# A change to a kernel

A Trainium2 kernel in raw Bass. Each change is traced through the code before it is run; then its result is given, and at the end why.

## The inputs

From the reference program:

~~~python
kernel_name = 'mk_macaron_d2_jaxref_r8_7617b0'
~~~

The reference program's inputs, by name, type and shape:

~~~text
L0_attn_x: float32 [4, 1024, 256]
L0_attn_wq: float32 [256, 256]
L0_attn_wk: float32 [256, 256]
L0_attn_wv: float32 [256, 256]
L0_attn_wo: float32 [256, 256]
L0_ffn_wq_gate: int32 [704, 256]
L0_ffn_s_gate: float32 [704]
L0_ffn_wq_up: int32 [704, 256]
L0_ffn_s_up: float32 [704]
L0_ffn_wq_down: int32 [256, 704]
L0_ffn_s_down: float32 [256]
L1_attn_W_qkv: float32 [256, 768]
L1_attn_W_o: float32 [256, 256]
L1_ffn_w_norm: float32 [256]
L1_ffn_w_router: float32 [256, 32]
L1_ffn_w_gate: float32 [32, 256, 176]
L1_ffn_w_up: float32 [32, 256, 176]
L1_ffn_w_down: float32 [32, 176, 256]
L1_ffn_sw_gate: float32 [256, 704]
L1_ffn_sw_up: float32 [256, 704]
L1_ffn_sw_down: float32 [704, 256]
L1_ffn_w_shared_gate: float32 [256, 1]
~~~

## The kernel

This version passes the check below. Parts that the changes do not touch are left out, as marked.

~~~python
import itertools
from contextlib import ExitStack
import concourse.bass as bass
from concourse import mybir
import numpy as np
F32 = mybir.dt.float32
BF16 = mybir.dt.bfloat16
F16 = mybir.dt.float16
I32 = mybir.dt.int32
U32 = mybir.dt.uint32
ALU = mybir.AluOpType
ACT = mybir.ActivationFunctionType
AX = mybir.AxisListType
P = 128
B, T, D = 4, 1024, 256
NTOK = B * T
NT = NTOK // P
TPB = T // P
KC = D // P
# ... lines 20 to 25 stand in the diff
CT = 4
NCH = NT // CT
CW = CT * P
SUMS = 16
TRASH = P
ZERO_POINT = 128.0
# ... lines 32 to 37 left out
START = 1
CONST = {}
_at = 0
for _name, _w in (("ident", P), ("tri", P), ("mask_qk", P), ("mask_kq", P), ("expert", NE),
                  ("iota", P), ("token_hi", NT), ("token_lo", NT), ("spare", 1), ("rows", NH * T // 2), ("turns", 2 * T)):
# ... lines 43 to 46 left out
def hid(j):
    return min(P, FF - j * P)
def constants():
# ... lines 50 to 59 left out
    token = p[:, None] + P * np.arange(NT)[None, :]
# ... lines 61 to 66 left out
    for _ in range(3):
        part = (rest.view(np.uint32) & np.uint32(0xFFFF0000)).view(np.float32)
        parts.append(part)
        rest = rest - part
    rows = np.ones((P, NH, T), np.float32)
    rows[0:6] = np.stack(parts + parts, 0)[:, :, None]
    rows[6:9] = np.repeat(P * (np.arange(TPB) - TPB // 2), P)
    rows[9:12] = np.tile(p, TPB)
# ... lines 75 to 85 left out
class Core:
    def __init__(self, nc, ctx, dram):
        self.nc, self.dram, self.sems = nc, dram, []
        def sb(name, shape, dt=F32):
            return ctx.enter_context(nc.sbuf_tensor(name, shape, dt))
        self.x = sb("x", [P, NT, D])
        self.mv = sb("mv", [P, NT, 2])
        self.rstd = sb("rstd", [P, NT])
        self.consts = sb("consts", [P, NKEPT])
        self.ident_b = sb("ident_b", [P, P], BF16)
# ... lines 96 to 111 stand in the diff
        self.nc.all_engine_barrier()
        self.sems = []
    def want_root(self):
        self.nc.scalar.activation(self.rooted[:], self.eps[:, 0:1], ACT.Sqrt)
    def const(self, name):
        lo, hi = CONST[name]
        return self.consts[:, lo:hi]
def scope(core, ctx, start=START):
    nc = core.nc
    def sb(name, shape, dt=F32):
        return ctx.enter_context(nc.sbuf_tensor(name, shape, dt))
    def ps(name, shape, dt=F32):
        return ctx.enter_context(nc.psum_tensor(name, shape, dt))
    def sem(name, start=start):
        semaphore = nc.alloc_semaphore(name=name)
        if start:
            nc.sync.sem_inc(semaphore, start)
        core.sems.append(semaphore)
        return semaphore
    return sb, ps, sem
def prepare_phase(core):
    nc, dram = core.nc, core.dram
    with ExitStack() as ctx:
        sb, ps, sem = scope(core, ctx)
        qg = sb("p_qg", [P, FB, D], I32)
        qu = sb("p_qu", [P, FB, D], I32)
        qd = sb("p_qd", [P, KC, FF], I32)
        sg = sb("p_sg", [P, FB])
        su = sb("p_su", [P, FB])
        wn = sb("p_wn", [P, 4, KC, D])
        fg = sb("p_fg", [P, FB, D])
        fu = sb("p_fu", [P, FB, D])
        fd = sb("p_fd", [P, KC, FF])
        bn = sb("p_bn", [P, NT, 6])
        srows = sb("p_rows", [P, 3, FF])
        prod = sb("p_prod", [P, FF])
# ... lines 148 to 163 stand in the diff
        nq = len(jobs)
        for w in range(4):
            dst = core.wqkvT if w < 3 else core.woT
            off = w * D if w < 3 else 0
            for kc in range(KC):
                for m in range(KC):
                    jobs.append((wn[:, w, m, kc * P:(kc + 1) * P], P, P,
                                 dst[:, kc, off + m * P:off + (m + 1) * P]))
        assert len(jobs) % 4 == 0
        nc.all_engine_barrier()
        with nc.Block() as block:
# ... lines 175 to 189 stand in the diff
                for s, b in (("L0_ffn_s_gate", sg), ("L0_ffn_s_up", su)):
                    v = dram[s].rearrange("(f a) -> f a", a=1)
                    pool.dma_start(b[:, 0:FB - 1].rearrange("p (j a) -> p j a", a=1),
                                   v[0:full].rearrange("(j p) a -> p j a", p=P)).then_inc(s_in, 16)
# ... lines 194 to 200 stand in the diff
                    act.wait_ge(turned, START + n + 1)
                    for i in range(4):
# ... lines 203 to 237 stand in the diff
                nc.vector.tensor_reduce(ends[:, 1:2], prod[:], AX.X, ALU.min).then_inc(scaled, 1)
                dve.wait_ge(scaled, START + 4)
                nc.vector.scalar_tensor_tensor(out=top[:], in0=ends[:, 1:2], scalar=-1.0, in1=ends[:, 0:1],
                                               op0=ALU.mult, op1=ALU.max).then_inc(scaled, 1)
                dve.wait_ge(scaled, START + 5)
                nc.vector.tensor_scalar(top[:], top[:], 1e-30, None, ALU.max).then_inc(scaled, 1)
                dve.wait_ge(scaled, START + 6)
                nc.vector.reciprocal(inv[:], top[:]).then_inc(scaled, 1)
                dve.wait_ge(scaled, START + 7)
# ... lines 247 to 252 stand in the diff
            @block.tensor
            def _(pe):
# ... lines 255 to 261 stand in the diff
                        k = n - 4
                        pe.wait_ge(stat if k % 2 == 0 else kept, START + k // 2 + 1)
                    for i in range(4):
                        src, rows, cols, _ = jobs[4 * n + i]
                        last = nc.tensor.transpose(tp[n % 4][0:cols, i, 0:rows], src, core.const("ident")[0:rows, 0:rows])
                    last.then_inc(turned, 1)
def ffn0_phase(core, tag):
    nc = core.nc
    with ExitStack() as ctx:
        sb, ps, sem = scope(core, ctx)
        xn = sb(tag + "xn", [P, CT, D])
        xh = sb(tag + "xh", [P, 2, KC, CW], F16)
        xl = sb(tag + "xl", [P, 2, KC, CW], F16)
        silu = sb(tag + "silu", [P, 2, CW])
        silu2 = sb(tag + "silu2", [P, 2, CW])
        silu2_s = sem(tag + "silu2")
        hT = sb(tag + "hT", [P, 2, CW])
        hh = sb(tag + "hh", [P, 2, FB, CW], F16)
        hl = sb(tag + "hl", [P, 2, FB, CW], F16)
        out = sb(tag + "out", [P, 2, D])
        hh_ready, hl_ready, out_s = sem(tag + "hh_s"), sem(tag + "hl_s"), sem(tag + "out_s")
        bn = sb(tag + "bn", [P, CT, 6])
# ... lines 284 to 287 left out
        meaned = sem(tag + "meaned")
        tp = ps(tag + "tp", [P, 2, KC, 2 * P])
        gate = ps(tag + "gate", [P, 2, CW])
        up = ps(tag + "up", [P, 2, CW])
        down = ps(tag + "down", [P, 2, 512])
        root, scales = sem(tag + "root"), sem(tag + "scales")
        normed, turned, xh_ready, xT_ready = (sem(tag + n) for n in ("normed", "turned", "xh_ready", "xT_ready"))
        gu_ready, silu_ready, h_ready = sem(tag + "gu"), sem(tag + "silu_s"), sem(tag + "h")
        down_ready, x_done, stats = sem(tag + "down_s"), sem(tag + "x_done"), sem(tag + "stats")
        ident = core.const("ident")
        nc.all_engine_barrier()
        with nc.Block() as block:
# ... lines 300 to 307 left out
            def _(pe):
                def turn(c):
                    for i in range(CT):
                        pe.wait_ge(normed, START + c * CT + i + 1)
                        if i % 2 == 0:
                            if not (isinstance(c, int) and c == 0):
                                pe.wait_ge(xT_ready, START + (c - 1) * 2 + i // 2 + 1)
                        for k in range(KC):
                            last = nc.tensor.transpose(tp[:, i // 2, k, (i % 2) * P:(i % 2 + 1) * P],
# ... lines 317 to 331 stand in the diff
                    if i == 0:
                        pe.wait_ge(hl_ready, START + c * FB + FB)
                    pe.wait_ge(out_s, START + c * CT + max(i - 1, 0))
                    for j in range(FB):
                        r = hid(j)
                        for part in (hh, hl):
                            last = nc.tensor.matmul(down[:, i % 2, 0:D], part[0:r, s, j, i * P:(i + 1) * P], core.cdT[0:r, j, :],
                                                    start=(j == 0 and part is hh), stop=(j == FB - 1 and part is hl))
# ... lines 340 to 352 left out
            def _(pool):
# ... lines 354 to 357 left out
                def chunk(c, s, ahead):
                    for j in range(FB):
                        if 1 <= j <= CT and not (isinstance(c, int) and c == 0):
                            add(c - 1, j - 1)
                        r = hid(j)
                        pool.wait_ge(hh_ready, START + c * FB + j + 1)
                        nc.gpsimd.tensor_tensor(hl[0:r, s, j, :], hT[0:r, j % 2, :], hh[0:r, s, j, :], ALU.subtract).then_inc(hl_ready, 1)
# ... lines 365 to 368 left out
            def _(act):
# ... lines 370 to 374 left out
                def upper_part(c, s, j):
                    r = hid(j)
                    act.wait_ge(h_ready, START + c * FB + j + 1)
                    nc.scalar.activation(hh[0:r, s, j, :], hT[0:r, j % 2, :], ACT.Copy).then_inc(hh_ready, 1)
                def tanh(c, j):
                    r = hid(j)
                    act.wait_ge(gu_ready, START + c * FB + j + 1)
                    if j or not (isinstance(c, int) and c == 0):
                        act.wait_ge(h_ready, START + c * FB + j - 1)
                    nc.scalar.activation(silu[0:r, j % 2, :], gate[0:r, j % 2, :], ACT.Tanh,
# ... lines 385 to 395 left out
                core.want_root()
            @block.vector
            def _(dve):
# ... lines 399 to 401 left out
                nc.vector.tensor_scalar(core.rstd[:], core.rstd[:], LIFT, None, ALU.mult).then_inc(scales, 1)
                dve.wait_ge(scales, START + 2)
                def means(c):
# ... lines 405 to 410 left out
                    nc.vector.tensor_scalar(mean[:], mean[:], 1.0 / D, None, ALU.mult).then_inc(meaned, 1)
                def normalise(c, i):
# ... lines 413 to 417 left out
                    nc.vector.tensor_scalar(xn[:, i, :], at(core.x, t), mean[:, i:i + 1],
                                            col(core.rstd, t), ALU.subtract, ALU.mult).then_inc(normed, 1)
                def hidden(c, j):
                    r = hid(j)
                    dve.wait_ge(silu_ready, START + c * FB + j + 1)
                    nc.vector.scalar_tensor_tensor(out=silu2[0:r, j % 2, :], in0=silu[0:r, j % 2, :], scalar=1.0,
                                                   in1=gate[0:r, j % 2, :], op0=ALU.add, op1=ALU.mult).then_inc(silu2_s, 1)
                    dve.wait_ge(silu2_s, START + c * FB + j + 1)
# ... lines 426 to 432 stand in the diff
                        cols = slice(b * 2 * P, (b + 1) * 2 * P)
                        nc.vector.tensor_tensor(xl[:, s, :, cols], tp[:, b], xh[:, s, :, cols], ALU.subtract).then_inc(xT_ready, 1)
                def residual(c, i):
                    t = c * CT + i
                    dve.wait_ge(down_ready, START + t + 1)
                    dve.wait_ge(x_done, START + c * CT + max(i - 1, 0))
                    nc.vector.tensor_tensor(out[:, i % 2, :], down[:, i % 2, 0:D], core.oscale[:], ALU.mult).then_inc(out_s, 1)
                def statistics(c, i):
                    dve.wait_ge(scales, START + 1)
                    dve.wait_ge(x_done, START + c * CT + i + 1)
                    nc.vector.bn_stats(bn[:, i, :], at(core.x, c * CT + i)).then_inc(stats, 1)
                def aggregate(c):
                    dve.wait_ge(stats, START + c * (CT + 1) + CT)
                    nc.vector.memset(carrier[:], 0.0)
                    for i in range(CT):
                        last = nc.vector.bn_aggr(mv4[:, i, :], bn[:, i, :])
# ... lines 449 to 451 left out
                def chunk(c, s, ahead):
                    for j in range(FB):
                        hidden(c, j)
                        before = not (isinstance(c, int) and c == 0)
                        if 1 <= j <= CT and before:
                            residual(c - 1, j - 1)
                            if j > 1:
                                statistics(c - 1, j - 2)
# ... lines 460 to 466 left out
                    if before:
                        statistics(c - 1, CT - 1)
# ... lines 469 to 482 left out
def mixture_phase(core, tag, load, final):
    nc, dram = core.nc, core.dram
    START = 0
# ... lines 486 to 494 left out
    acc = dram["acc"]
# ... lines 496 to 506 left out
    def acc_bank(n):
        return 0 if FIRST <= n <= LAST else n % 2
# ... lines 509 to 512 left out
    with ExitStack() as ctx:
        sb, ps, sem = scope(core, ctx, START)
        xn = sb(tag + "xn", [P, 2, RT, XW])
        xT = sb(tag + "xT", [P, KC, NTOK])
        silu = sb(tag + "silu", [P, 2, CW])
        silu2 = sb(tag + "silu2", [P, 2, CW])
        hT = sb(tag + "hT", [P, 2, FB, CW])
        wn = sb(tag + "wn", [P, KC])
        wr = sb(tag + "wr", [P, KC, NR])
        both = sb(tag + "both", [P, NT])
        keep = sb(tag + "keep", [P, NT])
# ... lines 524 to 540 left out
        before_ = sb(tag + "before", [P, RT + 1, NE], BF16)
        pos = sb(tag + "pos", [P, RT, TOPK])
        vals = sb(tag + "vals", [P, NT, VALS], BF16)
# ... lines 544 to 557 left out
        bn = sb(tag + "bn", [P, TPB, 6])
        back_in = xn[:].rearrange("p s i d -> p (s i d)")[:, 0:ROWS * CT * D].rearrange("p (q i d) -> p q i d", q=ROWS, i=CT)
        bank = ps(tag + "bank", [P, 8, 512])
        logits = bank[:, 5, 0:RT * NR].rearrange("p (i e) -> p i e", i=RT)
        ranks = bank[:, 5, 0:RT * NE].rearrange("p (i e) -> p i e", i=RT)
        table = bank[:, 7, 0:VALS * NE].rearrange("p (v e) -> p v e", v=VALS)
        e_dn, e_ht, e_gu, e_tp = bank[:, 5, 0:D], bank[0:EH, 1, 0:D], bank[:, 6, 0:2 * EF], bank[:, 7, 0:D]
        names = ("w_in s_in zeroed root1 root2 scales setup cleared normed turned xT_kept logit_s lg_kept shifted exp_s gated route "
                 "masked ranked ranks_used pos_s chosen marked spotted tabled index_s gu silu_s silu2_s h_s down_s scaled x_done "
                 "e_turned xgT_s e_gu_s e_silu_s e_silu2_s e_h_s h_turned hT_s dn_s y_s posted finished stats aggregated sent")
        (w_in, s_in, zeroed, root1, root2, scales, setup, cleared, normed, turned, xT_kept, logit_s, lg_kept, shifted, exp_s, gated, route,
         masked, ranked, ranks_used, pos_s, chosen, marked, spotted, tabled, index_s, gu_ready, silu_ready, silu2_s, h_ready, down_ready, scaled,
         x_done, e_turned, xgT_s, e_gu_s, e_silu_s, e_silu2_s, e_h_s, h_turned, hT_s, dn_s, y_s, posted, finished, stats, aggregated,
         sent) = (sem(tag + n) for n in names.split())
        xn_sent = [sem(f"{tag}xn_sent{s}") for s in range(2)]
        back = [sem(f"{tag}back{s}") for s in range(ROWS)]
        w_slot = [sem(f"{tag}w_slot{s}") for s in range(DEEP)]
        gathered = [sem(f"{tag}gathered{s}", 0) for s in range(XG)]
        added = sem(tag + "added", 0)
        ident = core.const("ident")
        nc.all_engine_barrier()
        with nc.Block() as block:
            @block.sync
            def _(sp):
                sp.dma_start(wn[:].rearrange("p (k a) -> p k a", a=1),
                             dram["L1_ffn_w_norm"].rearrange("(k p a) -> p k a", p=P, a=1)).then_inc(s_in, 16)
                sp.dma_start(wr[:, :, 0:NE], dram["L1_ffn_w_router"].rearrange("(k p) e -> p k e", p=P)).then_inc(s_in, 16)
# ... lines 585 to 592 stand in the diff
                    sp.wait_ge(chosen, START + r + 1)
                    rows = dram["xn"][r * RT * P:(r + 1) * RT * P, :]
                    sp.dma_start(rows.rearrange("(i p) d -> p i d", p=P), xn[:, r % 2]).then_inc(xn_sent[r % 2], 16)
                def weights(e):
                    s = e % DEEP
                    if e >= DEEP:
                        sp.wait_ge(dn_s, START + e - DEEP + 1)
                    for w, name in enumerate(("L1_ffn_w_gate", "L1_ffn_w_up")):
# ... lines 601 to 603 left out
                def rows_of(tensor, q):
                    return tensor[q * CW:(q + 1) * CW, :].rearrange("(i p) d -> p i d", p=P)
                def fetch(q):
                    if q >= ROWS:
                        sp.wait_ge(finished, START + q - ROWS + 1)
                    sp.dma_start(back_in[:, q % ROWS], rows_of(acc, q)).then_inc(back[q % ROWS], 16)
                sp.wait_ge(cleared, START + 1)
                sp.dma_start(dram["xn"][NTOK:NTOK + TRASH, :], zero[:]).then_inc(zeroed, 16)
                sp.dma_start(acc.rearrange("(q p) d -> p q d", p=P), spread(zero[:, 0:D], 1, NT + 1)).then_inc(zeroed, 16)
# ... lines 613 to 630 left out
            def _(pool):
# ... lines 632 to 639 left out
                def add(e):
# ... lines 641 to 644 left out
                    nc.gpsimd.indirect_dma_start(out=acc, out_offset=bass.IndirectOffsetOnAxis(ap=index[:, e:e + 1], axis=0),
# ... lines 646 to 660 left out
            def _(pe):
                def turn(r, p):
# ... lines 663 to 666 left out
                    out = (bank[:, 6, :] if r else bank[:, 4 + p, :]).rearrange("p (k c) -> p k c", k=KC)
# ... lines 668 to 671 left out
                def route_logits(r):
# ... lines 673 to 675 left out
                    for i in range(RT):
                        for k in range(KC):
                            last = nc.tensor.matmul(logits[:, i, :], xT[:, k, (r * RT + i) * P:(r * RT + i + 1) * P], wr[:, k, :],
# ... lines 679 to 685 left out
                    last.then_inc(ranked, 1)
                def enter(r, i):
                    pe.wait_ge(spotted, START + r * 2 + i // (RT // 2) + 1)
                    pe.wait_ge(marked, START + r + 1)
                    for k in range(TOPK):
                        last = nc.tensor.matmul(bank[:, 7, 0:VALS * NE], spots[:, i, k, :], marks[:, i, k].rearrange("p v e -> p (v e)"),
# ... lines 692 to 707 stand in the diff
                    t = c * CT + i
                    if i == 0:
                        pe.wait_ge(h_ready, START + (c + 1) * FB)
                    if t:
                        pe.wait_ge(x_done, START + t - (1 if i and down_bank(c, i) != down_bank(c, i - 1) else 0))
                    if down_bank(c, i) == 5:
                        pe.wait_ge(y_s, START + NE)
                    for j in range(FB):
                        r = hid(j)
                        last = nc.tensor.matmul(bank[:, down_bank(c, i), 0:D], hT[0:r, c % 2, j, i * P:(i + 1) * P],
# ... lines 718 to 728 left out
                def expert_turn_h(e):
# ... lines 730 to 732 left out
                    else:
                        pe.wait_ge(h_ready, START + FIRST)
# ... lines 735 to 757 left out
                    if n < NE:
                        expert_turn(n)
                    if 0 <= n - 3 < NE:
                        expert_down(n - 3)
                pe.wait_ge(s_in, START + 48)
                pe.wait_ge(setup, START + 1)
# ... lines 764 to 770 stand in the diff
                    if j == 0 and c < NS:
                        route_logits(c)
                    if j == 4 and c < NS:
                        rank(c)
                    if j in (2, 3) and 0 < c < NS:
                        for i in range(RT // 2):
# ... lines 777 to 787 left out
            def _(act):
# ... lines 789 to 791 left out
                act.wait_ge(s_in, START + 48)
                def keep_xT(r, p):
                    q = r * (RT // 2) + p
                    act.wait_ge(turned, START + q + 1)
                    out = (bank[:, 6, :] if r else bank[:, 4 + p, :]).rearrange("p (k c) -> p k c", k=KC)
                    for k in range(KC):
                        last = nc.scalar.activation(xT[:, k, 2 * q * P:2 * (q + 1) * P], out[:, k, :], ACT.Copy, scale=wn[:, k:k + 1])
# ... lines 799 to 804 left out
                def tanh(c, j):
                    n, r = c * FB + j, hid(j)
                    act.wait_ge(gu_ready, START + n + 1)
                    if n > 1:
                        act.wait_ge(h_ready, START + n - 1)
                    nc.scalar.activation(silu[0:r, j % 2, :], bank[0:r, acc_bank(n), :], ACT.Tanh, scale=0.5).then_inc(silu_ready, 1)
                def scale_x(c, i):
                    t = c * CT + i
                    nc.scalar.activation(core.x[:, t, :], core.x[:, t, :], ACT.Identity, scale=keep[:, t:t + 1],
                                         bias=shift[:, t:t + 1]).then_inc(scaled, 1)
# ... lines 815 to 851 left out
                if not final:
                    core.want_root()
            @block.vector
            def _(dve):
# ... lines 856 to 863 left out
                scale_step(nc.vector.tensor_tensor(tmp[:], core.rstd[:], core.mv[:, :, 1], ALU.mult))
                scale_step(nc.vector.tensor_tensor(tmp[:], tmp[:], core.rstd[:], ALU.mult))
# ... lines 866 to 870 left out
                scale_step(nc.vector.tensor_tensor(both[:], both[:], core.rstd[:], ALU.mult))
                def normalise(r, i):
# ... lines 873 to 876 left out
                    nc.vector.tensor_scalar(xn[:, r % 2, i, 0:D], core.x[:, t, :], core.mv[:, t, 0:1], both[:, t:t + 1],
                                            ALU.subtract, ALU.mult).then_inc(normed, 1)
                def hidden(c, j):
                    n, r = c * FB + j, hid(j)
                    dve.wait_ge(silu_ready, START + n + 1)
                    if j == 0 and c > 1:
                        dve.wait_ge(down_ready, START + (c - 1) * CT)
# ... lines 884 to 890 stand in the diff
                    dve.wait_ge(down_ready, START + t + 1)
                    nc.vector.scalar_tensor_tensor(out=core.x[:, t, :], in0=bank[:, down_bank(c, i), 0:D], scalar=hgate[:, t:t + 1],
                                                   in1=core.x[:, t, :], op0=ALU.mult, op1=ALU.add).then_inc(x_done, 1)
                done = 0
                def link(r, instruction):
                    nonlocal done
# ... lines 897 to 899 left out
                def shift_logits(r):
# ... lines 901 to 906 left out
                    nc.vector.tensor_tensor(prob[:], lg[:, :, 0:NE], spread(lmax[:], 2, NE), ALU.subtract).then_inc(shifted, 1)
                def choose(r):
                    mine = hgate[:, r * RT:(r + 1) * RT]
                    dve.wait_ge(exp_s, START + 2 * r + 2)
                    nc.vector.tensor_scalar(mine, mine, 4.0, 4.0, ALU.mult, ALU.add).then_inc(gated, 1)
                    link(r, nc.vector.tensor_reduce(total[:], prob[:], AX.X, ALU.add))
                    link(r, nc.vector.reciprocal(total[:], total[:]))
                    link(r, nc.vector.tensor_tensor(prob[:], prob[:], spread(total[:], 2, NE), ALU.mult))
# ... lines 915 to 935 left out
                def locate(r):
                    dve.wait_ge(ranked, START + r + 1)
                    nc.vector.tensor_tensor(hotr[:], hot[:], spread(ranks, 2, TOPK), ALU.mult).then_inc(ranks_used, 1)
# ... lines 939 to 954 left out
                def list_experts():
                    dve.wait_ge(tabled, START + NS * RT)
                    nc.vector.tensor_scalar(free[:], table[:, 0, :], 0.0, None, ALU.is_equal)
                    nc.vector.tensor_scalar(place[:], table[:, 0, :], 64.0, -64.0, ALU.mult, ALU.add).then_inc(index_s, 1)
# ... lines 959 to 961 left out
                    nc.vector.scalar_tensor_tensor(out=index[:], in0=free[:], scalar=core.const("spare"), in1=place[:],
                                                   op0=ALU.mult, op1=ALU.add).then_inc(index_s, 1)
                def expert_step(n):
                    e = n - 1
                    if 0 <= e < NE:
# ... lines 967 to 969 left out
                        nc.vector.scalar_tensor_tensor(out=e_silu2[:, e % 2, :], in0=e_silu[:, e % 2, :], scalar=1.0,
                                                       in1=e_gu[:, 0:EF], op0=ALU.add, op1=ALU.mult).then_inc(e_silu2_s, 1)
                        dve.wait_ge(e_silu2_s, START + e + 1)
                        nc.vector.tensor_tensor(e_h[:, e % 2, :], e_silu2[:, e % 2, :], e_gu[:, EF:2 * EF], ALU.mult).then_inc(e_h_s, 1)
                    e = n - LAG
                    if 0 <= e < NE:
# ... lines 976 to 978 left out
                        nc.vector.tensor_scalar(ys[:, e % 2, :], e_dn, xg[:, e % XG, D + e:D + e + 1], 0.25, ALU.mult, ALU.mult).then_inc(y_s, 1)
# ... lines 980 to 1029 left out
                if not final:
                    dve.wait_ge(stats, START + TPB // CT)
# ... lines 1032 to 1038 left out
def attention_phase(core, tag, second):
    nc, dram = core.nc, core.dram
    START = 0
    W = 6 * HD + (6 if second else 0)
    WM = W + 3
    GH = 4
    NG = NH // GH
    BG = B * NG
    HALF = 512
    QH = T // HALF
    KPH = HALF // P
    VS = HD + 1
# ... lines 1051 to 1103 left out
    with ExitStack() as ctx:
        sb, ps, sem = scope(core, ctx, START)
        xn = sb(tag + "xn", [P, 4, D])
        y = sb(tag + "y", [P, TPB, D])
        xT = sb(tag + "xT", [P, KC, T])
# ... lines 1109 to 1111 left out
        QT = sb(tag + "QT", [WM, NH, T], BF16)
        KT = sb(tag + "KT", [WM, NH, T], BF16)
# ... lines 1114 to 1134 left out
        bank = ps(tag + "bank", [P, 8, HALF])
# ... lines 1136 to 1138 left out
        (root, scales, ones, normed, filled, freed_dve, freed_act, high, rest, mid, split_s, parted, parted_dve, rows_in, v_group, m_step, mT_kept, m_rows, scored, exps, pv, y_kept, y_step, stats,
         aggregated) = (sem(tag + n) for n in names.split())
        if second:
            w_in, masked = sem(tag + "w_in"), sem(tag + "masked")
        else:
            t_in, shuffled, roped, roped_dve = (sem(tag + n) for n in ("t_in", "shuffled", "roped", "roped_dve"))
        if second:
            stats_rest, known_rest, root_rest = (sem(tag + n) for n in ("stats_rest", "known_rest", "root_rest"))
        written = [sem(f"{tag}written{s}") for s in range(4)]
        loaded = [sem(f"{tag}loaded{g}") for g in range(NG)]
        loaded_last = sem(tag + "loaded_last")
# ... lines 1150 to 1155 left out
        def load_first(eng, n):
            eng.wait_ge(written[n], START + 16)
            dst, q, which = ((KT, 1, (1, 0, 2, 1, 0, 0)) if n < 2 else (QT, 0, (0, 0, 0, 1, 1, 2)))
# ... lines 1159 to 1164 left out
        with nc.Block() as block:
            @block.sync
            def _(sp):
# ... lines 1168 to 1170 left out
                if second:
                    sp.dma_start(core.wqkvT[:], dram["L1_attn_W_qkv"].rearrange("(k p) e -> p k e", p=P)).then_inc(w_in, 16)
                    sp.dma_start(core.woT[:], dram["L1_attn_W_o"].rearrange("(k p) e -> p k e", p=P)).then_inc(w_in, 16)
# ... lines 1174 to 1179 left out
                def write(b, n):
# ... lines 1181 to 1185 left out
                    dst = dram["parts"][b, 1 - c % 2, :, c // 2 * P:(c // 2 + 1) * P, half * HALF:(half + 1) * HALF]
                    sp.dma_start(dst.rearrange("s p t -> p s t"), parts[:, n % 4]).then_inc(written[n % 4], 16)
                def load(b, g):
# ... lines 1189 to 1192 left out
                    for q, dst, which in ((0, QT, (0, 0, 0, 1, 1, 2)), (1, KT, (1, 0, 2, 1, 0, 0))):
                        for s in range(6):
                            src = dram["parts"][b, q, which[s], g * GH * HD:(g + 1) * GH * HD, :]
                            sp.dma_start(dst[s * HD:(s + 1) * HD, g * GH:(g + 1) * GH, :],
                                         src.rearrange("(j d) t -> d j t", d=HD)).then_inc(loaded[g], 16)
                def rows(G):
                    sp.wait_ge(mT_kept, START + G + 1)
                    for j in range(GH):
                        dst = QT[W:WM, G % NG * GH + j, :].rearrange("r (q c) -> r q c", c=P)
                        sp.dma_start(dst, mT[j * 3 * TPB:(j + 1) * 3 * TPB, :]).then_inc(m_rows, 16)
# ... lines 1203 to 1226 left out
            def _(pool):
                def split(b, n):
# ... lines 1229 to 1234 left out
                    else:
                        pool.wait_ge(shuffled, START + done + 1)
                        nc.gpsimd.tensor_tensor(z, z, turns[:, 0, at_], ALU.mult)
                        nc.gpsimd.tensor_tensor(r, r, turns[:, 1, at_], ALU.mult).then_inc(roped, 1)
# ... lines 1239 to 1245 left out
                    nc.gpsimd.tensor_tensor(z, z, p[:, 0], ALU.subtract).then_inc(split_s, 1)
# ... lines 1247 to 1249 left out
                    nc.gpsimd.tensor_tensor(p[:, 2], z, p[:, 1], ALU.subtract).then_inc(parted, 1)
                def values(G):
# ... lines 1252 to 1255 left out
                    dst = Vg[:, g, :, 0:GH * VS].rearrange("p k (j v) -> p k j v", j=GH)[:, :, :, 0:HD]
                    nc.gpsimd.tensor_copy(dst, V[:, :, g * GH:(g + 1) * GH, :]).then_inc(v_group, 1)
# ... lines 1258 to 1279 left out
            def _(pe):
                def fill(x):
# ... lines 1282 to 1307 left out
                    elif kind == "tokens":
                        pe.wait_ge(normed, START + x[1] * TPB + 2 * x[2] + 2)
# ... lines 1310 to 1313 left out
                    elif kind == "proj":
                        c, half = x[2] // 2, x[2] % 2
                        pe.wait_ge(freed_act, freed_at(("tokens", x[1], 2 * half + 1)))
                        cols = slice(((1 - c % 2) * 2 + c // 2) * P, ((1 - c % 2) * 2 + c // 2 + 1) * P)
# ... lines 1318 to 1367 left out
                if second:
                    pe.wait_ge(w_in, START + 32)
# ... lines 1370 to 1392 left out
            def _(act):
                nc.scalar.activation(core.rstd[:, 0:known], core.mv[:, 0:known, 1], ACT.Sqrt, bias=core.eps[:, 0:1]).then_inc(root, 1)
                def take(x):
# ... lines 1396 to 1399 left out
                    if kind == "tokens":
                        dst = xT[:, :, 2 * x[2] * P:2 * (x[2] + 1) * P]
# ... lines 1402 to 1425 left out
                def keep_y(G, half):
# ... lines 1427 to 1430 left out
                    nc.scalar.activation(Ysb[:, half, :], bank[:, 4, :], ACT.Copy).then_inc(y_kept, 1)
# ... lines 1432 to 1451 left out
                if second:
                    act.wait_ge(known_rest, START + 1)
                    nc.scalar.activation(core.rstd[:, TPB:NT], core.mv[:, TPB:NT, 1], ACT.Sqrt, bias=core.eps[:, 0:1]).then_inc(root_rest, 1)
# ... lines 1455 to 1473 left out
            def _(dve):
# ... lines 1475 to 1477 left out
                def normalise(b, i):
# ... lines 1479 to 1481 left out
                    nc.vector.tensor_scalar(xn[:, i % 4, :], core.x[:, t, :], core.mv[:, t, 0:1], core.rstd[:, t:t + 1],
                                            ALU.subtract, ALU.mult).then_inc(normed, 1)
# ... lines 1484 to 1493 left out
                def turned(n):
# ... lines 1495 to 1500 left out
                    nc.vector.tensor_tensor(r, r, turns[:, 1, at_], ALU.mult).then_inc(roped_dve, 1)
                    dve.wait_ge(roped_dve, START + 2 * n + 1)
                    nc.vector.tensor_tensor(z, z, r, ALU.add).then_inc(roped_dve, 1)
                def middle(n):
                    dve.wait_ge(high, START + n + 1)
                    nc.vector.tensor_tensor(staged(0, n)[0], staged(0, n)[0], parts[:, n, 0], ALU.subtract).then_inc(rest, 1)
                def lower(n):
                    dve.wait_ge(mid, START + n + 1)
                    nc.vector.tensor_tensor(parts[:, n, 2], staged(0, n)[0], parts[:, n, 1], ALU.subtract).then_inc(parted_dve, 1)
                def maxima(G):
# ... lines 1511 to 1515 left out
                    nc.vector.tensor_scalar(mparts[:, :, 0, :], m[:], -1.0, None, ALU.mult).then_inc(m_step, 1)
                    dve.wait_ge(m_step, START + G * 5 + 2)
                    nc.vector.scalar_tensor_tensor(out=mrest[:], in0=m[:], scalar=-1.0, in1=mparts[:, :, 0, :],
                                                   op0=ALU.mult, op1=ALU.subtract).then_inc(m_step, 1)
# ... lines 1520 to 1522 left out
                    nc.vector.tensor_tensor(mparts[:, :, 2, :], mrest[:], mparts[:, :, 1, :], ALU.subtract).then_inc(m_step, 1)
                def take(x):
# ... lines 1525 to 1531 left out
                    elif kind == "turn_m":
                        dve.wait_ge(m_rows, START + x[1] * GH * 16)
                        nc.vector.tensor_copy(mT[:], out[0:GH * 3 * TPB].bitcast(BF16)[:, 0:P]).then_inc(mT_kept, 1)
                        dve.wait_ge(mT_kept, START + x[1] + 1)
                        dve.sem_inc(freed_dve, 1)
                    elif kind == "turn_y":
# ... lines 1538 to 1546 left out
                        dst = y[:, half * KPH:(half + 1) * KPH, g * GH * HD:(g + 1) * GH * HD].rearrange("p i (j d) -> p i j d", d=HD)
                        nc.vector.tensor_tensor(dst, z[:, :, :, 0:HD], spread(rden[:, half], 3, HD), ALU.mult).then_inc(freed_dve, 1)
# ... lines 1549 to 1557 left out
                def statistics(b, n):
                    dve.wait_ge(freed_dve, freed_at(("out", b, n)))
                    for i in range(2):
                        nc.vector.bn_stats(bn8[:, 2 * n + i, :], core.x[:, b * TPB + 2 * n + i, :]).then_inc(stats, 1)
                def aggregate(b):
                    dve.wait_ge(stats, START + (b + 1) * TPB)
# ... lines 1564 to 1599 left out
                for G in range(BG):
                    b, g = G // NG, G % NG
                    if second and G == 0:
                        dve.wait_ge(root_rest, START + 1)
                        nc.vector.reciprocal(core.rstd[:, TPB:NT], core.rstd[:, TPB:NT]).then_inc(scales, 1)
# ... lines 1605 to 1623 left out
def program(nc, dram):
    nc.disable_value_cache = True
    with ExitStack() as ctx:
        ctx.enter_context(nc.allow_non_contiguous_dma(reason="per-channel scales, once"))
        core = Core(nc, ctx, dram)
        dram["xn"] = nc.dram_tensor("normalised", (NTOK + TRASH, D + NE), F32, kind="Internal").ap()
        dram["acc"] = nc.dram_tensor("acc", (NTOK + TRASH, D), F32, kind="Internal").ap()
        dram["parts"] = nc.dram_tensor("parts", (B, 2, 3, D, T), BF16, kind="Internal").ap()
# ... lines 1632 to 1647 left out
def kernel(**inputs):
# ... lines 1649 to 1651 left out
    arrays, dram = {}, {}
# ... lines 1653 to 1655 left out
    for name, a in arrays.items():
        dram[name[3:]] = nc.dram_tensor(name, a.shape, mybir.dt.from_np(a.dtype), kind="ExternalInput").ap()
    dram["out"] = nc.dram_tensor("out_0", OUT_SHAPE, F32, kind="ExternalOutput").ap()
# ... lines 1659 to 1661 left out
~~~

## The check

Each version is built for the chip and then run in the instruction-level simulator with its race detector on. The run must end, and the outputs must be finite and agree with the reference within bounds. A version can fail by a data race, a semaphore race, a deadlock, NaN or inf, wrong values, a read of memory that it has not written, or a refusal by the build. The simulator fills memory that was never written with NaN and refuses most reads of bytes that still belong to an earlier tile. The race detector takes semaphore waits and drains, with what follows from them, as order. Queue order serves between TensorE's matmuls and transposes, except in the row-tile case below; on another engine it does not order a compute instruction's write after an earlier compute instruction's read, whatever the distance. It also counts as data races, when nothing orders them, two engines on one PSUM bank and 32-partition quadrant, reads included; two matmuls from different row tiles of one tiling mode into one bank and quadrant; and two Pool instructions in which different Q7 cores both read or both write the same 16 partitions, the cores being counted from each operand's start partition. A wait on an engine's compute instruction covers its earlier compute instructions. Most reads of SBUF or PSUM bytes last written under another tensor's name are refused, padding included.

## Change 1, to the kernel above

~~~diff
--- before.py
+++ after.py
@@ -20,6 +20,8 @@
 NH, HD = 16, 16
 FF = 704
 FB = -(-FF // P)
+FM = (FB - 1) * P
+FR = FF - FM
 NE, TOPK, CAP, EF = 32, 4, 128, 176
 EH = EF // 2
 DEEP = 4
@@ -96,16 +98,18 @@
         self.eps = sb("eps", [P, 2])
         self.rooted = sb("rooted", [P, 1])
     def first_weights(self, ctx):
-        self.cgT = ctx.enter_context(self.nc.sbuf_tensor("cgT", [P, KC, FF], F16))
-        self.cuT = ctx.enter_context(self.nc.sbuf_tensor("cuT", [P, KC, FF], F16))
+        self.cgT = ctx.enter_context(self.nc.sbuf_tensor("cgT", [P, KC, FM], F16))
+        self.cuT = ctx.enter_context(self.nc.sbuf_tensor("cuT", [P, KC, FM], F16))
+        self.ctT = ctx.enter_context(self.nc.sbuf_tensor("ctT", [P, KC, P], F16))
         self.cdT = ctx.enter_context(self.nc.sbuf_tensor("cdT", [P, FB, D], F16))
         self.hscale = ctx.enter_context(self.nc.sbuf_tensor("hscale", [P, FB, 2], F32))
         self.oscale = ctx.enter_context(self.nc.sbuf_tensor("oscale", [P, D], F32))
         self.wqkvT = ctx.enter_context(self.nc.sbuf_tensor("wqkvT", [P, KC, 3 * D], F32))
         self.woT = ctx.enter_context(self.nc.sbuf_tensor("woT", [P, KC, D], F32))
     def second_weights(self, ctx):
-        self.wgT = ctx.enter_context(self.nc.sbuf_tensor("wgT", [P, KC, FF], F32))
-        self.wuT = ctx.enter_context(self.nc.sbuf_tensor("wuT", [P, KC, FF], F32))
+        self.wgT = ctx.enter_context(self.nc.sbuf_tensor("wgT", [P, KC, FM], F32))
+        self.wuT = ctx.enter_context(self.nc.sbuf_tensor("wuT", [P, KC, FM], F32))
+        self.wtT = ctx.enter_context(self.nc.sbuf_tensor("wtT", [P, KC, P], F32))
         self.wdT = ctx.enter_context(self.nc.sbuf_tensor("wdT", [P, FB, D], F32))
     def clear_semaphores(self):
         self.nc.clear_and_free_semaphores(self.sems)
@@ -148,16 +152,17 @@
         ends = sb("p_ends", [P, 2])
         top = sb("p_top", [P, 1])
         inv = sb("p_inv", [P, 1])
-        r_in, scaled, bned = sem("p_r_in"), sem("p_scaled"), sem("p_bned")
+        scaled, bned = sem("p_scaled"), sem("p_bned")
         tp = [ps(f"p_tp{i}", [P, 4, P]) for i in range(4)]
-        c_in, q_in, s_in, w_in, x_in = sem("p_c_in"), sem("p_q_in"), sem("p_s_in", 0), sem("p_w_in"), [sem(f"p_x_in{b}") for b in range(B)]
+        c_in, s_in, w_in, x_in = sem("p_c_in"), sem("p_s_in", 0), sem("p_w_in"), [sem(f"p_x_in{b}") for b in range(B)]
+        qg_in, qu_in, qd_in = sem("p_qg_in"), sem("p_qu_in"), sem("p_qd_in")
         deq, turned, kept, stat = sem("p_deq"), sem("p_turned"), sem("p_kept"), sem("p_stat")
         jobs = []
         for q, (src, dst) in enumerate(((fg, core.cgT), (fu, core.cuT))):
             for kc in range(KC):
                 for j in range(FB):
-                    jobs.append((src[0:hid(j), j, kc * P:(kc + 1) * P], hid(j), P,
-                                 dst[:, kc, j * P:j * P + hid(j)]))
+                    kept_at = dst[:, kc, j * P:(j + 1) * P] if j < FB - 1 else core.ctT[:, kc, q * FR:(q + 1) * FR]
+                    jobs.append((src[0:hid(j), j, kc * P:(kc + 1) * P], hid(j), P, kept_at))
         for j in range(FB):
             for kc in range(KC):
                 jobs.append((fd[:, kc, j * P:j * P + hid(j)], P, hid(j), core.cdT[0:hid(j), j, kc * P:(kc + 1) * P]))
@@ -175,15 +180,18 @@
             @block.sync
             def _(sp):
                 sp.dma_start(core.consts[:], dram["consts"][:, 0:NKEPT]).then_inc(c_in, 16)
-                for q, s, a, b in (("L0_ffn_wq_gate", "L0_ffn_s_gate", qg, sg), ("L0_ffn_wq_up", "L0_ffn_s_up", qu, su)):
-                    full = (FB - 1) * P
-                    sp.dma_start(a[:, 0:FB - 1, :], dram[q][0:full, :].rearrange("(j p) d -> p j d", p=P)).then_inc(q_in, 16)
-                    sp.dma_start(a[0:hid(FB - 1), FB - 1, :], dram[q][full:FF, :]).then_inc(q_in, 16)
-                sp.dma_start(qd[:], dram["L0_ffn_wq_down"].rearrange("(k p) f -> p k f", p=P)).then_inc(q_in, 16)
-                for i, (name, w) in enumerate((("L0_ffn_s_gate", FF), ("L0_ffn_s_up", FF), ("L0_ffn_s_down", D))):
-                    sp.dma_start(srows[:, i, 0:w], dram[name].rearrange("(a f) -> a f", a=1).to_broadcast([P, w])).then_inc(r_in, 16)
+                full = (FB - 1) * P
+                for q, a, came in (("L0_ffn_wq_gate", qg, qg_in), ("L0_ffn_wq_up", qu, qu_in)):
+                    sp.dma_start(a[:, 0:FB - 1, :], dram[q][0:full, :].rearrange("(j p) d -> p j d", p=P)).then_inc(came, 16)
+                    sp.dma_start(a[0:hid(FB - 1), FB - 1, :], dram[q][full:FF, :]).then_inc(came, 16)
+                sp.dma_start(qd[:], dram["L0_ffn_wq_down"].rearrange("(k p) f -> p k f", p=P)).then_inc(qd_in, 16)
                 for w, name in enumerate(("L0_attn_wq", "L0_attn_wk", "L0_attn_wv", "L0_attn_wo")):
                     sp.dma_start(wn[:, w], dram[name].rearrange("(m p) d -> p m d", p=P)).then_inc(w_in, 16)
+                for i, (name, w) in enumerate((("L0_ffn_s_gate", FF), ("L0_ffn_s_up", FF), ("L0_ffn_s_down", D))):
+                    sp.dma_start(srows[:, i, 0:w], dram[name].rearrange("(a f) -> a f", a=1).to_broadcast([P, w])).then_inc(s_in, 16)
+                for b in (2, 3):
+                    sp.dma_start(core.x[:, b * TPB:(b + 1) * TPB, :],
+                                 dram["L0_attn_x"][b].rearrange("(i p) d -> p i d", p=P)).then_inc(x_in[b], 16)
             @block.gpsimd
             def _(pool):
                 full = (FB - 1) * P
@@ -194,7 +202,7 @@
                     pool.dma_start(b[0:hid(FB - 1), FB - 1:FB], v[full:FF]).then_inc(s_in, 16)
             @block.scalar
             def _(act):
-                for b in range(B):
+                for b in (0, 1):
                     act.dma_start(core.x[:, b * TPB:(b + 1) * TPB, :],
                                   dram["L0_attn_x"][b].rearrange("(i p) d -> p i d", p=P)).then_inc(x_in[b], 16)
                 for n in range(1, len(jobs) // 4, 2):
@@ -203,35 +211,48 @@
                         _, rows, cols, dst = jobs[4 * n + i]
                         last = nc.scalar.activation(dst, tp[n % 4][0:cols, i, 0:rows], ACT.Copy)
                     last.then_inc(kept, 1)
+                core.want_root()
             @block.vector
             def _(dve):
                 nc.vector.memset(core.eps[:, 0:1], LN_EPS)
                 nc.vector.memset(core.eps[:, 1:2], RMS_EPS)
                 dve.wait_ge(c_in, START + 16)
                 nc.vector.tensor_copy(core.ident_b[:], core.const("ident"))
-                for t in range(NT):
-                    if t % TPB == 0:
-                        dve.wait_ge(x_in[t // TPB], START + 16)
-                    nc.vector.bn_stats(bn[:, t, :], core.x[:, t, :]).then_inc(bned, 1)
-                dve.wait_ge(q_in, START + 16 * 5)
-                for q, f in ((qg, fg), (qu, fu)):
-                    for j in range(FB):
-                        r = hid(j)
-                        nc.vector.tensor_scalar(f[0:r, j, :], q[0:r, j, :], ZERO_POINT, None, ALU.subtract).then_inc(deq, 1)
-                for k in range(KC):
-                    nc.vector.tensor_scalar(fd[:, k, :], qd[:, k, :], ZERO_POINT, None, ALU.subtract).then_inc(deq, 1)
-                for n in range(0, len(jobs) // 4, 2):
+                def statistics(b):
+                    dve.wait_ge(x_in[b], START + 16)
+                    for t in range(b * TPB, (b + 1) * TPB):
+                        nc.vector.bn_stats(bn[:, t, :], core.x[:, t, :]).then_inc(bned, 1)
+                def keep(n):
                     dve.wait_ge(turned, START + n + 1)
                     for i in range(4):
                         _, rows, cols, dst = jobs[4 * n + i]
                         last = nc.vector.tensor_copy(dst, tp[n % 4][0:cols, i, 0:rows])
                     last.then_inc(stat, 1)
-                dve.wait_ge(s_in, 16 * 4)
+                dve.wait_ge(qg_in, START + 32)
+                for j in range(FB):
+                    r = hid(j)
+                    nc.vector.tensor_scalar(fg[0:r, j, :], qg[0:r, j, :], ZERO_POINT, None, ALU.subtract).then_inc(deq, 1)
+                keep(0)
+                dve.wait_ge(qu_in, START + 32)
+                for j in range(FB):
+                    r = hid(j)
+                    nc.vector.tensor_scalar(fu[0:r, j, :], qu[0:r, j, :], ZERO_POINT, None, ALU.subtract).then_inc(deq, 1)
+                keep(2)
+                statistics(0)
+                dve.wait_ge(qd_in, START + 16)
+                for k in range(KC):
+                    nc.vector.tensor_scalar(fd[:, k, :], qd[:, k, :], ZERO_POINT, None, ALU.subtract).then_inc(deq, 1)
+                keep(4)
+                keep(6)
+                keep(8)
+                statistics(1)
+                keep(10)
+                keep(12)
+                dve.wait_ge(s_in, 16 * 7)
                 for r, j in ((P, slice(0, FB - 1)), (hid(FB - 1), slice(FB - 1, FB))):
                     nc.vector.tensor_scalar(core.hscale[0:r, j, 0], sg[0:r, j], 0.5 / LIFT, None, ALU.mult)
                     nc.vector.scalar_tensor_tensor(out=core.hscale[0:r, j, 1], in0=sg[0:r, j], scalar=HLIFT / LIFT ** 2,
                                                    in1=su[0:r, j], op0=ALU.mult, op1=ALU.mult).then_inc(scaled, 1)
-                dve.wait_ge(r_in, START + 16 * 3)
                 nc.vector.tensor_tensor(prod[:], srows[:, 0], srows[:, 1], ALU.mult).then_inc(scaled, 1)
                 dve.wait_ge(scaled, START + 3)
                 nc.vector.tensor_reduce(ends[:, 0:1], prod[:], AX.X, ALU.max)
@@ -247,6 +268,8 @@
                 for r, j in ((P, slice(0, FB - 1)), (hid(FB - 1), slice(FB - 1, FB))):
                     nc.vector.tensor_scalar(core.hscale[0:r, j, 1], core.hscale[0:r, j, 1], inv[0:r], None, ALU.mult)
                 nc.vector.tensor_scalar(core.oscale[:], srows[:, 2, 0:D], top[:], 0.25 / HLIFT, ALU.mult, ALU.mult)
+                statistics(2)
+                statistics(3)
                 for t in range(NT):
                     dve.wait_ge(bned, START + t + 1)
                     nc.vector.bn_aggr(core.mv[:, t, :], bn[:, t, :])
@@ -255,7 +278,7 @@
                 pe.wait_ge(c_in, START + 16)
                 for n in range(len(jobs) // 4):
                     if 4 * n < nq:
-                        pe.wait_ge(deq, START + 2 * FB + KC)
+                        pe.wait_ge(deq, START + (FB if 4 * n < KC * FB else 2 * FB if 4 * n < 2 * KC * FB else 2 * FB + KC))
                     else:
                         pe.wait_ge(w_in, START + 16 * 4)
                     if n >= 4:
@@ -317,15 +340,15 @@
                                                        xn[:, i, k * P:(k + 1) * P], ident)
                         last.then_inc(turned, 1)
                 def gate_up(c, s, j):
-                    r = hid(j)
                     if j == 0:
                         pe.wait_ge(xT_ready, START + c * 2 + 2)
                     if j or not (isinstance(c, int) and c == 0):
                         pe.wait_ge(h_ready, START + c * FB + j - 1)
-                    for w, acc in ((core.cgT, gate), (core.cuT, up)):
+                    for w, acc in ((core.cgT, gate), (core.cuT, up)) if j < FB - 1 else ((core.ctT, gate),):
+                        cols = slice(j * P, (j + 1) * P) if j < FB - 1 else slice(0, P)
                         for k in range(KC):
                             for part in (xh, xl):
-                                last = nc.tensor.matmul(acc[0:r, j % 2, :], w[:, k, j * P:j * P + r], part[:, s, k, :],
+                                last = nc.tensor.matmul(acc[:, j % 2, :], w[:, k, cols], part[:, s, k, :],
                                                         start=(k == 0 and part is xh), stop=(k == KC - 1 and part is xl))
                     last.then_inc(gu_ready, 1)
                 def down_proj(c, s, i):
@@ -426,7 +449,8 @@
                     if j or not (isinstance(c, int) and c == 0):
                         dve.wait_ge(hl_ready, START + c * FB + j - 1)
                     nc.vector.scalar_tensor_tensor(out=hT[0:r, j % 2, :], in0=silu2[0:r, j % 2, :], scalar=core.hscale[0:r, j, 1:2],
-                                                   in1=up[0:r, j % 2, :], op0=ALU.mult, op1=ALU.mult).then_inc(h_ready, 1)
+                                                   in1=up[:, j % 2, :] if j < FB - 1 else gate[FR:P, j % 2, :],
+                                                   op0=ALU.mult, op1=ALU.mult).then_inc(h_ready, 1)
                 def lower_parts(c, s):
                     for b in range(2):
                         dve.wait_ge(xh_ready, START + c * 2 + b + 1)
@@ -585,8 +609,11 @@
                 sp.dma_start(wr[:, :, NE:NR], dram["L1_ffn_w_shared_gate"].rearrange("(k p) e -> p k e", p=P)).then_inc(s_in, 16)
                 full = (FB - 1) * P
                 if load:
-                    sp.dma_start(core.wgT[:], dram["L1_ffn_sw_gate"].rearrange("(k p) f -> p k f", p=P)).then_inc(w_in, 16)
-                    sp.dma_start(core.wuT[:], dram["L1_ffn_sw_up"].rearrange("(k p) f -> p k f", p=P)).then_inc(w_in, 16)
+                    gates, ups = (dram[n].rearrange("(k p) f -> p k f", p=P) for n in ("L1_ffn_sw_gate", "L1_ffn_sw_up"))
+                    sp.dma_start(core.wgT[:], gates[:, :, 0:FM]).then_inc(w_in, 16)
+                    sp.dma_start(core.wuT[:], ups[:, :, 0:FM]).then_inc(w_in, 16)
+                    sp.dma_start(core.wtT[:, :, 0:FR], gates[:, :, FM:FF]).then_inc(w_in, 16)
+                    sp.dma_start(core.wtT[:, :, FR:P], ups[:, :, FM:FF]).then_inc(w_in, 16)
                     sp.dma_start(core.wdT[:, 0:FB - 1, :], dram["L1_ffn_sw_down"][0:full].rearrange("(j p) d -> p j d", p=P)).then_inc(w_in, 16)
                     sp.dma_start(core.wdT[0:hid(FB - 1), FB - 1, :], dram["L1_ffn_sw_down"][full:FF]).then_inc(w_in, 16)
                 def send_xn(r):
@@ -692,16 +719,18 @@
                                                 start=(r == 0 and i == 0 and k == 0), stop=(r == NS - 1 and i == RT - 1 and k == TOPK - 1))
                     last.then_inc(tabled, 1)
                 def gate_up(c, j):
-                    n, r = c * FB + j, hid(j)
+                    n = c * FB + j
                     if prior(n) >= 0:
                         pe.wait_ge(h_ready, START + prior(n) + 1)
                     if n > LAST and acc_bank(n):
                         pe.wait_ge(hT_s, START + NE)
                     if j == 0:
                         pe.wait_ge(xT_kept, START + (c + 1) * CT // 2)
-                    for w, out in ((core.wgT, bank[:, acc_bank(n), :]), (core.wuT, bank[:, 2 + acc_bank(n), :])):
+                    gate, up = bank[:, acc_bank(n), :], bank[:, 2 + acc_bank(n), :]
+                    for w, out in ((core.wgT, gate), (core.wuT, up)) if j < FB - 1 else ((core.wtT, gate),):
+                        cols = slice(j * P, (j + 1) * P) if j < FB - 1 else slice(0, P)
                         for k in range(KC):
-                            last = nc.tensor.matmul(out[0:r, :], w[:, k, j * P:j * P + r], xT[:, k, c * CW:(c + 1) * CW],
+                            last = nc.tensor.matmul(out, w[:, k, cols], xT[:, k, c * CW:(c + 1) * CW],
                                                     start=(k == 0), stop=(k == KC - 1))
                     last.then_inc(gu_ready, 1)
                 def down_proj(c, i):
@@ -764,7 +793,7 @@
                 for p in range(RT // 2):
                     turn(0, p)
                 if load:
-                    pe.wait_ge(w_in, START + 64)
+                    pe.wait_ge(w_in, START + 96)
                 for c, j in slots:
                     if c < NCH:
                         gate_up(c, j)
@@ -884,7 +913,8 @@
                     nc.vector.scalar_tensor_tensor(out=silu2[0:r, j % 2, :], in0=silu[0:r, j % 2, :], scalar=1.0,
                                                    in1=bank[0:r, acc_bank(n), :], op0=ALU.add, op1=ALU.mult).then_inc(silu2_s, 1)
                     dve.wait_ge(silu2_s, START + n + 1)
-                    nc.vector.tensor_tensor(hT[0:r, c % 2, j, :], silu2[0:r, j % 2, :], bank[0:r, 2 + acc_bank(n), :], ALU.mult).then_inc(h_ready, 1)
+                    nc.vector.tensor_tensor(hT[0:r, c % 2, j, :], silu2[0:r, j % 2, :],
+                                            bank[:, 2 + acc_bank(n), :] if j < FB - 1 else bank[FR:P, acc_bank(n), :], ALU.mult).then_inc(h_ready, 1)
                 def residual(c, i):
                     t = c * CT + i
                     dve.wait_ge(scaled, START + t + 1)
~~~

### Trace

1. Hunks in order.
 - FM=640 and FR=64 are new (FF=704, P=128, FB=6, KC=2).
 - `cgT`/`cuT` and `wgT`/`wuT` narrow to 640 columns; `ctT` and `wtT` [P,2,128] are new.
 - Prepare: `r_in` and `q_in` go, `qg_in`, `qu_in`, `qd_in` come, and the job targets change.
 - The sync queue gets reordered loads, `srows` on `s_in`, and x for b=2,3. ACT loads b=0,1 and ends in `want_root`.
 - The DVE body is re-ordered, with `s_in` waited at 112. The PE `deq` threshold is staged.
 - ffn0: the last block is one matmul group into `gate`, and `hidden` reads `gate[FR:P]`.
 - Mixture: six `w_in` loads, `wtT`, bank reads at [FR:P], and the wait at 96.

2. Space. Per partition, `cgT`+`cuT` were 2·2·704·2 = 5632 bytes. Now they are 2·2·640·2 + 2·128·2 = 5120+512 = 5632. The F32 set was 11264 and is 10240+1024 = 11264. There is no growth.

3. Are all bytes of `ctT` written? The gate job j=5 of kc=0 is job 5 (n=1, ACT), and of kc=1 is job 11 (n=2, DVE). They fill columns 0:64. The up jobs are 17 (n=4, DVE) and 23 (n=5, ACT), filling 64:128. Each copies `tp[n%4][0:128, i, 0:64]` into a [128,64] target, so shapes agree. The halves are disjoint, and the phase change with its barrier precedes the reader. For j<5 the targets cover 0:640 of `cgT` and `cuT` exactly.

4. The staged `deq` counts. There are 12 gate, 12 up, 12 down and 16 attention jobs: 52 jobs, n=0..12, nq=36. For n=0..2, 4n<12 gives START+6; n=3..5 gives START+12; n=6..8 gives START+14. DVE issues six gate increments, then six up, then two down. Each threshold is met only once the matching source is dequantised.

5. Can the new DVE order deadlock with PE? `keep(0)` needs PE n=0, which needs deq 6, already issued. `keep(2)` needs n=2, also deq 6. `keep(4)` needs n=4: deq 12 and `stat` START+1 from `keep(0)`. It also needs n=3, which has no buffer wait. `keep(6)` needs deq 14, issued before `keep(4)`, plus `stat` START+2 from `keep(2)`, and n=5 with `kept` START+1 from ACT n=1. `keep(8)` needs `stat` START+3 from `keep(4)`. `keep(10)` needs START+4 from `keep(6)`, and n=9 with `w_in`. `keep(12)` needs START+5 from `keep(8)`, and n=11 with `kept` START+4 from ACT n=7. Every predecessor lies earlier in its own queue, so no cycle forms. Statistics waits depend only on loads.

6. The load semaphores. `qg_in` and `qu_in` each take two DMAs, waited at START+32; `qd_in` takes one, waited at START+16. Each wait is for the full total, so no partial mix satisfies it. `s_in` takes four pool DMAs and three sync DMAs, 7·16=112, starting from 0. The wait `dve.wait_ge(s_in, 16 * 7)` again needs everything. That covers `sg`, `su` and all three `srows` loads, replacing the removed `r_in` wait ahead of `prod`.

7. Is a semaphore shared by software and hardware DMA queues legal? The Trainium skill's DMA page says a DMA semaphore should be dedicated and be 0 at first DMA use, and that with several DMAs in flight an intermediate count proves nothing. Here the start is 0 and only the grand total is waited on. That page describes both kinds of DMA as adding 16 in total. It does not say whether a mixed semaphore is refused, so some uncertainty stays on this point, without a printed line that breaks.

8. Statistics order. `statistics(0..3)` run in t order, each incrementing `bned`. The closing loop waits START+t+1 before `bn_aggr` of t, so `bn[:, t]` is written. x[2] and x[3] arrive on sync, each with its own `x_in[b]`, waited at START+16. The `scaled` count is still 2 after the scale loop and 3 after `prod`, as the wait START+3 expects.

9. `core.want_root()` on ACT reads `eps[:, 0:1]`, written by the DVE memset. Is that ordered? ACT's last loop trip waits `turned` START+12. PE reached that after waits on `deq`, whose DVE increments come after the memset. The chain DVE→PE→ACT closes it. `rooted` is ACT's own output, and the printed phases rewrite it only across phase barriers.

10. ffn0 last block, j=5, slot 1. `ctT[:, k, 0:128]` is stationary, with four matmuls (k, part), start on the first and stop on the last, into `gate[:, 1, :]`: 128 rows by 512 columns, one bank. Rows 0:64 are the gate, rows 64:128 the up projection. The wait is `h_ready` ≥ START+6c+4, so hidden j=3, the previous user of slot 1, has finished. For c=0, j=0 the wait is skipped and the bank is fresh; j=1 waits START+0.

11. Readers of that bank. ACT tanh reads rows 0:64 after `gu_ready`. DVE waits `silu_ready`, makes silu2 from `gate[0:64]`, waits `silu2_s`, then reads `gate[64:128]` and increments `h_ready`. The next PE write to slot 1 is (c+1, j=1), waiting START+6(c+1), which is hidden(c,5). So the later read of the gate bank is covered. `up` slot 1 was last read at j=3 and is next rewritten under that same wait.

12. Operand legality. `scalar_tensor_tensor` has in0 SBUF rows 0:64, the scalar at SBUF rows 0:64, in1 PSUM rows 64:128 and output SBUF rows 0:64. Does the mismatch trip the quadrant rule? The Trainium skill's VectorE page restricts two SBUF inputs starting in different quadrants; here only one tensor input is SBUF, and the pointer scalar shares its quadrant. Only one tensor input is from PSUM. For j<5, r=128, so `up[:, ...]` matches.

13. Mixture loads. The local START is 0. The six DMAs are two for `wgT`/`wuT`, two halves of `wtT` and two for `wdT`: 96, the new wait. The `wtT` halves are 0:64 and 64:128, from columns 640:704, so all 128 columns are defined before PE reads.

14. Mixture `gate_up`, j=5: two matmuls (k=0,1) into `bank[:, acc_bank(n), :]`. `hidden` reads rows 0:64, then `bank[FR:P, acc_bank(n), :]`, before `h_ready`. In the range FIRST..LAST everything uses bank 0, and PE waits `h_ready` START+prior(n)+1. `prior` is left out, but it guards this same bank, which `hidden` already read until silu2, and the releasing increment comes after the new read. Bank 1 returns from `e_ht` only after `hT_s`; bank 2+acc is simply not touched at j=5.

15. Weighing. No printed line yields a race, an unmet wait or unwritten bytes. The riskiest new access is the DVE read of `gate[FR:P]`, closed by the PE's `h_ready` wait before slot 1 is rewritten. The mixed use of `s_in` is the residual doubt, against which stands the total-only wait at 112. The forecast is a pass.

Verdict before the run: it passes the check (chance of passing: 82 in 100).

### Result

The version failed with a semaphore race.

~~~text
SemaphoreRace: SP (I-88) increments semaphore 103:p_s_in from 64 to 80 and is not ordered after Pool (I-401)'s wait for it >= 64, which can be met by Pool (I-95) (incremented it to 16), Pool (I-96) (incremented it to 32), Pool (I-97) (incremented it to 48), Pool (I-98) (incremented it to 64) and also by Pool (I-96) (incremented it to 32), Pool (I-97) (incremented it to 48), Pool (I-98) (incremented it to 64) and this update: on hardware the wait may pass after either.
~~~

## Trying a fix

The message names SP (I-88), a sync DMA that adds 16 to `p_s_in`, and Pool (I-401), a Pool wait for at least 64. Pool (I-95) to (I-98) are the four scale loads into `sg` and `su`, 4·16 = 64 from a start of 0. The change makes the three `srows` loads increment `s_in` too. One of them can stand in for the first Pool load, so the wait may pass before all four have landed. Nothing orders SP's increment after that wait, or after the four. The DVE wait for 112 does not help. No printed line holds the Pool wait; likely it closes the block over Pool's own DMAs. The repair must keep sync increments off `s_in`: a separate `r_in` does so without touching the load order. No other printed semaphore mixes the two queues.

~~~diff
--- before.py
+++ after.py
@@ -153,5 +153,5 @@
         top = sb("p_top", [P, 1])
         inv = sb("p_inv", [P, 1])
-        scaled, bned = sem("p_scaled"), sem("p_bned")
+        r_in, scaled, bned = sem("p_r_in"), sem("p_scaled"), sem("p_bned")
         tp = [ps(f"p_tp{i}", [P, 4, P]) for i in range(4)]
         c_in, s_in, w_in, x_in = sem("p_c_in"), sem("p_s_in", 0), sem("p_w_in"), [sem(f"p_x_in{b}") for b in range(B)]
@@ -189,5 +189,5 @@
                     sp.dma_start(wn[:, w], dram[name].rearrange("(m p) d -> p m d", p=P)).then_inc(w_in, 16)
                 for i, (name, w) in enumerate((("L0_ffn_s_gate", FF), ("L0_ffn_s_up", FF), ("L0_ffn_s_down", D))):
-                    sp.dma_start(srows[:, i, 0:w], dram[name].rearrange("(a f) -> a f", a=1).to_broadcast([P, w])).then_inc(s_in, 16)
+                    sp.dma_start(srows[:, i, 0:w], dram[name].rearrange("(a f) -> a f", a=1).to_broadcast([P, w])).then_inc(r_in, 16)
                 for b in (2, 3):
                     sp.dma_start(core.x[:, b * TPB:(b + 1) * TPB, :],
@@ -249,5 +249,6 @@
                 keep(10)
                 keep(12)
-                dve.wait_ge(s_in, 16 * 7)
+                dve.wait_ge(s_in, 16 * 4)
+                dve.wait_ge(r_in, START + 16 * 3)
                 for r, j in ((P, slice(0, FB - 1)), (hid(FB - 1), slice(FB - 1, FB))):
                     nc.vector.tensor_scalar(core.hscale[0:r, j, 0], sg[0:r, j], 0.5 / LIFT, None, ALU.mult)
~~~

`s_in` again receives only Pool's four increments, so both waits for 64 need exactly its total. `r_in` starts at START and gains 48 from `srows`; DVE waits for all of it before `prod` and `oscale`. The phase holds one semaphore more than the failing version. The remaining risk is a second fault hidden behind this one, in left-out uses of the narrowed weights or in the mixture's bank reads, though the printed waits there appear complete. Chance of passing: 87 in 100.

The patched version passed the check.

The run confirms that, with sync's `srows` increments on `r_in`, the message is gone and nothing else fails the check; the patched version was not run on a chip. It cures the fault and keeps the new load order and staged waits. It gives up the shared `s_in`. The `hscale` steps still wait for `srows`, as they did in change 1; that wait could stand just before `prod`. That a generated wait closes the block is a guess at what is not printed.

## Why change 1 failed

The deciding rule is the message's: an increment that a wait for at least a count did not count, and that can stand in for one that it counted, must be ordered after that wait, or after the increments that it counted. The Trainium skill's DMA page points the same way, asking for a dedicated semaphore. Before the change only the Pool's four loads raised `s_in`, so 64 was its total and had one meaning.

On a chip the Pool wait could pass early. Whether data suffers is unclear (not run): DVE still waits for 112 before its reads, and what the Pool wait protects is not printed.

The trace in hindsight. Step 7 reached the place and let it go. It recited that a DMA semaphore should be dedicated, then set the point aside with "only the grand total is waited on", as step 6 had said that the wait at `16 * 7` "again needs everything". Both hold for the DVE wait only; that no other engine waits on `s_in` was assumed. Step 15 repeated the error when it set "the total-only wait at 112" against the doubt. Step 7 asked whether a mixed semaphore is refused, not which smaller sums become ambiguous.

The printed code gave a hint: the Pool's DMAs total exactly 64 on a semaphore made specially with `sem("p_s_in", 0)`, while `r_in` kept SP's loads apart. The Pool wait itself is not in the printed body, so its value likely needed knowledge of what is generated for Pool DMAs; the cited rule alone justified keeping the doubt open.

Step 14 also overreached: it says the omitted `prior` "guards this same bank", which is a guess that the passing run does not contradict. The `keep` and `deq` values of steps 4 and 5 recount correctly.

To carry over. When a change adds increments to a semaphore, check every count at which any engine may wait, generated waits included, and not only the new grand total. An increment that such a wait for at least a count does not count, and that can stand in for one that it counts, must be ordered after the wait, or after the increments that the wait counts.
